# A change to a kernel

A Trainium2 kernel in Tile. Each change is traced through the code before it is run; then its result is given, and at the end why.

## The kernel

This version passes the check below. Parts that the changes do not touch are left out, as marked.

~~~python
from contextlib import ExitStack
import concourse.bass as bass
import concourse.tile as tile
from concourse import mybir
from concourse.masks import make_identity
from concourse._compat import with_exitstack
F32 = mybir.dt.float32
F16 = mybir.dt.float16
BF16 = mybir.dt.bfloat16
I32 = mybir.dt.int32
U16 = mybir.dt.uint16
AF = mybir.ActivationFunctionType
# ... lines 13 to 15 left out
def _bcast_rows(ap, n_part, width, offset=0):
    return bass.AP(tensor=ap.tensor, offset=ap.offset + offset, ap=[[0, n_part], [1, width]])
F32R = mybir.dt.float32r
N = 1250
T = 10
ROWS = [min(128, N - t * 128) for t in range(T)]
PE_ = 125
J = 3
GE = J * PE_
NG = 110
W = 16
NPAD = 1280
def general_arm(tc, out_ctx, x, src, dst, etype, ln_w, w_rel, w_root, conv_bias, wo, w_gat, a_gat, out,
                ident, ones, eps5, eps6, const, wt, xs_full, cnt_raw):
    nc = tc.nc
    ctx = out_ctx
    N, D = x.shape
    E = src.shape[0]
    F = w_root.shape[1]
    P = 125
    T = N // P
    NCH = E // P
    QP = 110
    J = NCH // QP
    U = 8
    KD = D // 128
# ... lines 42 to 44 left out
    FB = [(0, 128), (128, 256), (256, F)]
    xs = [t_[:P] for t_ in xs_full]
    cnt = cnt_raw.bitcast(U16)[:P, :T * 2 * N].rearrange("p (t r n) -> p t r n", t=T, r=2)
    lnw = const.tile([128, KD], F32, name="lnw_g")
    bias = const.tile([P, F], F32, name="bias_g")
    wpool_ctx = ExitStack()
    wo_p = wpool_ctx.enter_context(tc.tile_pool(name="wo_p", bufs=1, side="right"))
    wcat = [w[:, :3 * F] for w in wt]
    wo_sb = wo_p.tile([128, 3, D], F32, name="wo_g")
    with ExitStack() as ec:
        ep = ec.enter_context(tc.tile_pool(name="ep", bufs=1))
        eraw = ep.tile([QP, 3, J * P], I32, name="eraw")
        for i, (a, eng) in enumerate(((dst, nc.sync), (src, nc.scalar), (etype, nc.gpsimd))):
            eng.dma_start(eraw[:, i, :], a.rearrange("(q e) -> q e", q=QP))
        lnw_row = ep.tile([KD, 128], F32, name="lnw_row")
        nc.scalar.dma_start(lnw_row, ln_w.rearrange("(k p) -> k p", p=128))
        nc.scalar.dma_start(bias, _bcast_rows(conv_bias, P, F))
        for t in range(T):
            nc.sync.dma_start(xs[t], x[t * P:(t + 1) * P, :])
        for i, w in enumerate((w_root, w_rel[0], w_rel[1])):
            for k in range(KD):
                nc.scalar.dma_start(wcat[k][:, i * F:(i + 1) * F], w[k * 128:(k + 1) * 128, :])
        for i, (f0, f1) in enumerate(FB):
            nc.gpsimd.dma_start(wo_sb[:f1 - f0, i, :], wo[f0:f1, :])
# ... lines 69 to 71 left out
        nc.vector.scalar_tensor_tensor(
            ef[:, 0], eraw[:, 2, :].rearrange("q (j e) -> q j e", j=J), float(N), dstf,
            op0=ALU.mult, op1=ALU.add,
        )
        nc.vector.tensor_copy(ef[:, 1], eraw[:, 1, :].rearrange("q (j e) -> q j e", j=J))
        meta = ep.tile([P, NCH + U, 2], F32, name="meta")
        nc.vector.memset(meta[:, NCH:, :], -4.0 * N)
# ... lines 79 to 91 left out
        nc.vector.tensor_scalar(chunk_back, chunk_no, -1.0, float(NCH + 1), op0=ALU.mult, op1=ALU.add)
        lo = ep.tile([QP, J], F32, name="lo")
        nc.vector.tensor_reduce(lo, dstf, AX.X, ALU.min)
        nc.vector.tensor_scalar_add(lo, lo, -float(P))
        hi = ep.tile([QP, J], F32, name="hi")
        nc.vector.tensor_reduce(hi, dstf, AX.X, ALU.max)
        hit = ep.tile([QP, T, J], F32, name="hit")
        nc.vector.tensor_tensor(hit, first_node, lo[:, None, :].to_broadcast([QP, T, J]), ALU.is_gt)
        hit2 = ep.tile([QP, T, J], F32, name="hit2")
        nc.vector.tensor_tensor(hit2, first_node, hi[:, None, :].to_broadcast([QP, T, J]), ALU.is_le)
        nc.vector.tensor_mul(hit, hit, hit2)
        ends = ep.tile([QP, 2, T, J], F32, name="ends")
        for i, c in enumerate((chunk_back, chunk_no)):
            nc.vector.tensor_mul(ends[:, i], hit, c[:, None, :].to_broadcast([QP, T, J]))
        ends_q = ep.tile([QP, 2 * T], F32, name="ends_q")
        nc.vector.tensor_reduce(ends_q, ends.rearrange("q i t j -> q (i t) j"), AX.X, ALU.max)
        bounds = ep.tile([1, 2, T], I32, name="bounds")
        with tc.tile_pool(name="eps", bufs=2, space=PSUM) as eps:
            for i in range(2):
                for j in range(J):
                    pt = eps.tile([128, 128], F32, name="pt")
                    nc.tensor.transpose(pt[:P, :QP], ef[:, i, j, :], ident[:QP, :QP])
                    nc.vector.tensor_scalar_add(
                        meta[:, j:NCH:J, i], pt[:P, :QP], -float(N) if i == 0 else 0.0
# ... lines 116 to 124 left out
            nc.vector.tensor_scalar(ends_r[:, 0], ends_r[:, 0], -1.0, float(NCH), op0=ALU.mult, op1=ALU.add)
# ... lines 126 to 128 left out
            nc.tensor.transpose(pt[:, :KD], lnw_row, ident[:KD, :KD])
            nc.vector.tensor_copy(lnw, pt[:, :KD])
# ... lines 131 to 135 left out
        def add_zeros(acc, start):
            for r in range(2):
                for n, (c0, c1) in enumerate(SPLIT):
                    nc.tensor.matmul(acc[:, r, n, :c1 - c0], zeros[:, :128], zeros[:, :c1 - c0],
                                     start=start, stop=not start)
        for t in range(T):
# ... lines 142 to 145 left out
            with tc.For_i(begin, end, U) as c:
                cur = cur_p.tile([P, U, 2], F32, name="cur")
                nc.vector.tensor_copy(cur, meta[:, bass.ds(c, U), :])
                for u in range(U):
# ... lines 150 to 153 left out
                    for r in range(2):
                        for n, (c0, c1) in enumerate(SPLIT):
                            nc.tensor.matmul(acc[:, r, n, :c1 - c0], hot_d[:, r, :], hot_s[:, c0:c1],
                                             start=False, stop=False)
            add_zeros(acc, False)
            for n, (c0, c1) in enumerate(SPLIT):
                nc.vector.tensor_copy(cnt[:, t, 0, c0:c1], acc[:P, 0, n, :c1 - c0])
                nc.scalar.activation(cnt[:, t, 1, c0:c1], acc[:P, 1, n, :c1 - c0], AF.Copy)
    yh = ctx.enter_context(tc.tile_pool(name="yh", bufs=1))
    ps = ctx.enter_context(tc.tile_pool(name="ps", bufs=2, space=PSUM))
# ... lines 164 to 166 left out
    def norm_relu(work, xt):
# ... lines 168 to 173 left out
        nc.scalar.activation(rstd, mv[:, 1:2], AF.Sqrt, bias=eps5[:P], scale=1.0)
        nc.vector.reciprocal(rstd, rstd)
        nmr = small("nmr")
        nc.vector.scalar_tensor_tensor(nmr, mv[:, 0:1], -1.0, rstd, op0=ALU.mult, op1=ALU.mult)
        h = work.tile([P, D], F32, name="h")
        nc.scalar.activation(h, xt, AF.Relu, bias=nmr, scale=rstd)
        return h
    def transposed(work, h, scale):
        hT = work.tile([128, KD, P], F32, name="hT")
        for g in range(KD // 4):
# ... lines 184 to 188 left out
            if scale is None:
                nc.scalar.activation(o, pt[:, :, :P], AF.Copy)
            else:
                nc.vector.tensor_mul(
                    o, pt[:, :, :P], scale[:, 4 * g:4 * g + 4, None].to_broadcast([128, 4, P])
# ... lines 194 to 201 left out
    with tc.tile_pool(name="work1", bufs=1) as work:
        def norms(t, _):
            h = norm_relu(work, xs[t])
            sq = work.tile([P, D], F32, name="sq", bufs=1)
            ssq = small("ssq")
            nc.scalar.activation(sq, h, AF.Square, accum_out=ssq)
            rms = small("rms")
            nc.scalar.activation(rms, ssq, AF.Sqrt, bias=eps6[:P], scale=1.0 / D)
            nc.vector.reciprocal(rms, rms)
            nc.gpsimd.tensor_add(xs[t], xs[t], h)
# ... lines 212 to 215 left out
        def products(t, kept):
            hT, rms = kept
            py = ps.tile([P, 2, 512], F32, name="mm")
            for n in range(2):
                for k in range(KD):
                    nc.tensor.matmul(py[:, n, :HALF], hT[:, k, :], wcat[k][:, n * HALF:(n + 1) * HALF],
                                     start=(k == 0), stop=(k == KD - 1))
            y = yh.tile([P, WY], F32, name=f"y{t}", tag=f"yh{t}")
            ys[t] = y
            nc.vector.scalar_tensor_tensor(y[:, :F], py[:, 0, :F], rms, bias, op0=ALU.mult, op1=ALU.add)
            nc.vector.tensor_scalar(y[:, F:HALF], py[:, 0, F:HALF], rms, None, op0=ALU.mult)
            nc.scalar.activation(y[:, HALF:2 * F], py[:, 1, :2 * F - HALF], AF.Copy, scale=rms)
            nc.scalar.activation(y[:, 2 * F + 1:3 * F + 1], py[:, 1, 2 * F - HALF:HALF], AF.Copy, scale=rms)
# ... lines 229 to 231 left out
    wg = wt
    for k in range(KD):
        nc.sync.dma_start(wg[k], w_gat[k * 128:(k + 1) * 128, :])
    with tc.tile_pool(name="work2", bufs=1) as work:
        def by_src(t, _):
# ... lines 237 to 250 left out
        def means(t, both):
            pm = ps.tile([P, 2, 512], F32, name="mm")
            for r, cs in enumerate(both):
                for s in range(T):
                    nc.tensor.matmul(pm[:, r, :F + 1], cs[:, s, :],
                                     ys[s][:, F + r * (F + 1):F + (r + 1) * (F + 1)],
                                     start=(s == 0), stop=(s == T - 1))
            o = work.tile([P, F], F32, name="o")
            for r in range(2):
                inv = small("inv")
                nc.vector.tensor_scalar_max(inv, pm[:, r, F:F + 1], 1.0)
                nc.vector.reciprocal(inv, inv)
                nc.vector.scalar_tensor_tensor(o, pm[:, r, :F], inv, ys[t][:, :F] if r == 0 else o,
                                               op0=ALU.mult, op1=ALU.add)
            ex = work.tile([P, F], F32, name="ex", bufs=1)
            nc.vector.tensor_scalar_min(ex, o, 0.0)
            nc.scalar.activation(ex, ex, AF.Exp)
            nc.vector.tensor_scalar_add(ex, ex, -1.0)
            nc.vector.scalar_tensor_tensor(o, o, 0.0, ex, op0=ALU.max, op1=ALU.add)
            return o
        def way_back(t, o):
            pt = ps.tile([128, 4, 128], F32, name="tp", bufs=4)
            for i, (f0, f1) in enumerate(FB):
                nc.tensor.transpose(pt[:f1 - f0, i, :P], o[:, f0:f1], ident[:P, :P])
            oT = work.tile([128, 3, P], F32, name="oT", bufs=1)
            nc.vector.tensor_copy(oT[:, :2, :], pt[:, :2, :P])
            nc.vector.tensor_copy(oT[:F - 256, 2, :], pt[:F - 256, 2, :P])
            po = ps.tile([P, 2, 512], F32, name="mm")
            for n in range(2):
                for i, (f0, f1) in enumerate(FB):
                    nc.tensor.matmul(po[:, n, :], oT[:f1 - f0, i, :],
                                     wo_sb[:f1 - f0, i, n * 512:(n + 1) * 512],
                                     start=(i == 0), stop=(i == 2))
            nc.vector.tensor_add(xs[t], xs[t], po.rearrange("p a b -> p (a b)"))
        in_stages(by_src, means, way_back)
    hs = {}
    n_al = const.tile([P, T], F32, name="n_al")
    n_ar = const.tile([P, T], F32, name="n_ar")
    with tc.tile_pool(name="work3", bufs=1) as work:
        a_sb = work.tile([P, 2, D], F32, name="a_sb", bufs=1)
        nc.scalar.dma_start(a_sb.rearrange("p a d -> p (a d)"), _bcast_rows(a_gat, P, 2 * D))
        def product(t, hT):
            ph = ps.tile([P, 2, 512], F32, name="mm")
            for n in range(2):
                for k in range(KD):
                    nc.tensor.matmul(ph[:, n, :], hT[:, k, :], wg[k][:, n * 512:(n + 1) * 512],
                                     start=(k == 0), stop=(k == KD - 1))
            hg = yh.tile([P, D], F32, name=f"h{t}", tag=f"yh{t}")
            hs[t] = hg
            nc.scalar.activation(hg, ph.rearrange("p a b -> p (a b)"), AF.Copy)
            for i, acc in enumerate((n_al, n_ar)):
                scr = work.tile([P, D], F32, name="scr", bufs=1)
                nc.vector.scalar_tensor_tensor(scr, hg, -1.0, a_sb[:, i, :], op0=ALU.mult, op1=ALU.mult,
                                               accum_out=acc[:, t:t + 1])
        in_stages(lambda t, _: norm_relu(work, xs[t]), lambda t, h: transposed(work, h, None), product)
    wpool_ctx.close()
    with tc.tile_pool(name="work4", bufs=1) as work:
        rows = work.tile([P, T, P], F32, name="rows", bufs=1)
        for g0 in range(0, T, 4):
            n = min(4, T - g0)
            pt = ps.tile([128, 4, 128], F32, name="tp", bufs=4)
            for i in range(n):
                nc.tensor.transpose(pt[:P, i, :P], n_al[:, g0 + i:g0 + i + 1].to_broadcast([P, P]),
                                    ident[:P, :P])
            nc.vector.tensor_copy(rows[:, g0:g0 + n, :], pt[:P, :n, :P])
        def weights(s, _):
            cols = slice(s * P, (s + 1) * P)
            c = work.tile([P, T, P], F32, name="c")
            nc.vector.tensor_tensor(c, cnt[:, :, 0, cols], cnt[:, :, 1, cols], ALU.add)
            z = work.tile([P, T, P], F32, name="z")
            nc.vector.tensor_tensor(z, rows[:, s:s + 1, :].to_broadcast([P, T, P]),
                                    n_ar[:, :, None].to_broadcast([P, T, P]), ALU.add)
            nc.vector.scalar_tensor_tensor(z, z, 0.1, z, op0=ALU.mult, op1=ALU.min)
            nc.vector.scalar_tensor_tensor(z, c, 1e30, z, op0=ALU.mult, op1=ALU.min)
            nc.scalar.activation(z, z, AF.Exp)
            nc.vector.tensor_mul(c, c, z)
            return c
        def sums(s, c):
            pp = ps.tile([P, 2, 512], F32, name="mm")
            prs = ps.tile([128, 4, 128], F32, name="tp", bufs=4)
            for t in range(T):
                st, sp = t == 0, t == T - 1
                nc.tensor.matmul(prs[:P, 0, 0:1], c[:, t, :], ones[:P], start=st, stop=sp)
                for n in range(2):
                    nc.tensor.matmul(pp[:, n, :], c[:, t, :], hs[t][:, n * 512:(n + 1) * 512],
                                     start=st, stop=sp)
            inv = small("inv")
            nc.vector.tensor_scalar_add(inv, prs[:P, 0, 0:1], 1e-5)
            nc.vector.reciprocal(inv, inv)
            hp = work.tile([P, D], F32, name="hp")
            nc.vector.tensor_scalar(hp, pp.rearrange("p a b -> p (a b)"), inv, None, op0=ALU.mult)
            ex = work.tile([P, D], F32, name="ex")
            nc.vector.tensor_scalar_min(ex, hp, 0.0)
            nc.scalar.activation(ex, ex, AF.Exp)
            nc.vector.scalar_tensor_tensor(ex, ex, -1.0, xs[s], op0=ALU.add, op1=ALU.add)
            nc.vector.scalar_tensor_tensor(ex, hp, 0.0, ex, op0=ALU.max, op1=ALU.add)
            nc.sync.dma_start(out[s * P:(s + 1) * P, :], ex)
        in_stages(weights, sums)
def fast_arm(tc, ctx, w_root, conv_bias, wo, w_gat, a_gat, out,
             ident, eps5, eps6, lnw, const, wt, wcat, bias, xs, cnt_raw,
             meta, keys, lows, hot_ck, ck, bases, iota_lo, iota_key, iota_ck):
    nc = tc.nc
    D = w_gat.shape[0]
    F = w_root.shape[1]
    KD = D // 128
    HF = F // 2
    FB = [(0, 128), (128, 256)]
# ... lines 358 to 360 left out
    ps = ctx.enter_context(tc.tile_pool(name="ps", bufs=2, space=PSUM))
# ... lines 362 to 364 left out
    def bank(name, dtype=F32):
        return ps.tile([128, 4, 128], dtype, name=name, tag="tp", bufs=3)
    def own_bank(name):
        return ps.tile([128, 4, 128], F32, name=name, tag="own", bufs=1)
    def norm_relu(work, xt, n):
# ... lines 370 to 375 left out
        nc.scalar.activation(rstd[:n], mv[:n, 1:2], AF.Sqrt, bias=eps5[:n], scale=1.0)
        nc.vector.reciprocal(rstd[:n], rstd[:n])
        nmr = small("nmr")
        nc.vector.scalar_tensor_tensor(nmr[:n], mv[:n, 0:1], -1.0, rstd[:n], op0=ALU.mult, op1=ALU.mult)
        h = work.tile([128, D], F32, name="h")
        nc.scalar.activation(h[:n], xt[:n], AF.Relu, bias=nmr[:n], scale=rstd[:n])
        return h
    def transposed(work, h, n, turn):
        hT = work.tile([128, KD, 128], F32, name="hT", bufs=2)
        for g in range(KD // 4):
            pt = bank("tp")
# ... lines 387 to 396 left out
    with ExitStack() as c1:
        hot = c1.enter_context(tc.tile_pool(name="hot", bufs=5))
        work = c1.enter_context(tc.tile_pool(name="work1", bufs=2))
        c1.enter_context(tc.manual_schedule(
            engines={mybir.EngineType.PE, mybir.EngineType.DVE, mybir.EngineType.Activation}))
        los = {}
        def low_hots(q):
            los[q // 2] = hot.tile([PE_, 128, 2 * J], BF16, name="lo", bufs=2)
            nc.vector.tensor_tensor(
                los[q // 2], iota_lo,
                lows[:, q:q + 2, :].rearrange("p q j -> p (q j)")[:, None, :].to_broadcast([PE_, 128, 2 * J]),
                ALU.is_equal,
            )
        def carry_hots(q, q1):
            nc.vector.tensor_tensor(hot_ck[:, q:q1], iota_ck[:, None, :].to_broadcast([PE_, q1 - q, 2 * T]),
                                    ck[:, q:q1, None].to_broadcast([PE_, q1 - q, 2 * T]), ALU.is_equal)
        def chunks():
            for q in range(NG):
# ... lines 415 to 418 left out
                acc = (own_bank if q % 4 == 3 else bank)("acc").rearrange("p a b -> p (a b)")
                a3 = acc[:, :2 * T * W].rearrange("p (c w) -> p c w", w=W)
                if q:
                    last = los[(q - 1) // 2][:, :, ((q - 1) % 2) * J + J - 1]
                    carry = (a3[:, :, 0:1], last, hot_ck[:, q - 1, :, None])
                for j in range(J):
# ... lines 425 to 430 left out
                    if j == J - 1:
                        b = nc.values_load(bases[0:1, q:q + 1], engines=[mybir.EngineType.Activation],
# ... lines 433 to 436 left out
        def some(n):
            for _ in range(n):
                next(chunk, None)
        hs_, hTs, rmss, sts, mvs, rstds, pys, rests_ = {}, {}, {}, {}, {}, {}, {}, {}
        def statistics(t, i):
            n = ROWS[t]
            if i == 0:
                sts[t] = sm.tile([128, 2, 6], F32, name="st")
            nc.vector.bn_stats(sts[t][:n, i, :], xs[t][:n, i * 512:(i + 1) * 512])
            if i == 1:
                mvs[t] = mv = sm.tile([128, 2], F32, name="mv")
                nc.vector.bn_aggr(mv[:n], sts.pop(t)[:n])
                rstds[t] = rstd = small("rstd")
                nc.scalar.activation(rstd[:n], mv[:n, 1:2], AF.Sqrt, bias=eps5[:n], scale=1.0)
        def norm(t):
            n, mv, rstd = ROWS[t], mvs.pop(t), rstds.pop(t)
            nc.vector.reciprocal(rstd[:n], rstd[:n])
            nmr = small("nmr")
            nc.vector.scalar_tensor_tensor(nmr[:n], mv[:n, 0:1], -1.0, rstd[:n], op0=ALU.mult, op1=ALU.mult)
            hs_[t] = h = work.tile([128, D], F32, name="h")
            nc.scalar.activation(h[:n], xs[t][:n], AF.Relu, bias=nmr[:n], scale=rstd[:n])
        def square(t):
            n = ROWS[t]
            sq = work.tile([128, D], F32, name="sq", tag="rest", bufs=1)
            ssq = small("ssq")
            nc.scalar.activation(sq[:n], hs_[t][:n], AF.Square, accum_out=ssq[:n])
            rmss[t] = rms = small("rms")
            nc.scalar.activation(rms[:n], ssq[:n], AF.Sqrt, bias=eps6[:n], scale=1.0 / D)
        def turn(t, g):
            if g == 0:
                hTs[t] = work.tile([128, KD, 128], F32, name="hT", bufs=2), []
            n, pt = ROWS[t], bank("tp")
# ... lines 469 to 472 left out
        def scaled(t, g):
            n, (hT, pts) = ROWS[t], hTs[t]
            for i in range(4):
                k = 4 * g + i
                if g == 0:
                    nc.scalar.activation(hT[:, k, :n], pts[g][:, i, :n], AF.Copy, scale=lnw[:, k:k + 1])
                else:
                    nc.vector.tensor_scalar(hT[:, k, :n], pts[g][:, i, :n], lnw[:, k:k + 1], None, op0=ALU.mult)
        def residual(t):
            n = ROWS[t]
            nc.gpsimd.dma_start(xs[t][:n], hs_.pop(t)[:n], accum_op=ALU.add)
        def first_part(t):
            n, py = ROWS[t], pys[t]
# ... lines 486 to 490 left out
            nc.vector.scalar_tensor_tensor(
                y0[:n].rearrange("p (a b) -> p a b", a=2), py[:n, :, F:F + HF], rms[:n],
                bias[:n].rearrange("p (a b) -> p a b", a=2), op0=ALU.mult, op1=ALU.add,
            )
            nc.scalar.activation(yb[:n, 0, :, :F], py[:n, :, :F], AF.Copy, scale=rms[:n])
            nc.gpsimd.memset(yb[:n, 0, :, F:F + 1], 1.0)
        def second_part(t):
            n, py, yb, rms = ROWS[t], pys.pop(t), ybs[t], rmss.pop(t)
            rest = work.tile([128, D], F32, name="rest", tag="rest", bufs=1)[:, :2 * F].rearrange("p (r f) -> p r f", r=2)
            rests_[t] = rest
            nc.vector.scalar_tensor_tensor(rest[:n], py[:n, :, :F], rms[:n], yb[:n, 0, :, :F],
                                           op0=ALU.mult, op1=ALU.subtract)
            nc.scalar.activation(yb[:n, 1, :, :F], rest[:n], AF.Copy)
        def third_part(t):
            n, rest, yb = ROWS[t], rests_.pop(t), ybs[t]
            nc.vector.tensor_tensor(yb[:n, 2, :, :F], rest[:n], yb[:n, 1, :, :F], ALU.subtract)
# ... lines 507 to 510 left out
        norm(0)
# ... lines 512 to 514 left out
        scaled(0, 0)
        some(1)
        scaled(0, 1)
        done, ahead = 5, 5
        SK = 2 * KD
        for t in range(T):
            pys[t] = ps.tile([128, 2, 512], F32, name="mm")
            for i in range(SK):
                r, k = divmod(i, KD)
                if t:
                    if i == 3:
                        first_part(t - 1)
                    elif i == 7:
                        second_part(t - 1)
                    elif i == 10:
                        third_part(t - 1)
                if i == 6:
                    residual(t)
                if t == 0 and i in (1, 2):
                    statistics(1, i - 1)
                if t == 0 and i == 3:
                    norm(1)
                if t == 0 and i in (5, 7):
                    square(i // 6)
                if t + 2 < T:
                    if i in (6, 9):
                        statistics(t + 2, (i - 6) // 3)
                    elif i == 11:
                        norm(t + 2)
                    elif i == 13:
                        square(t + 2)
                if t + 1 < T:
                    if i in (8, 10):
                        turn(t + 1, i // 10)
                    elif i == 9:
                        scaled(t + 1, 0)
                    elif i == 12:
                        scaled(t + 1, 1)
                nc.tensor.matmul(pys[t][:ROWS[t], r, :F + HF], hTs[t][0][:, k, :ROWS[t]], wcat[k][:, r, :],
                                 start=(k == 0), stop=(k == KD - 1))
                want = min(NG * J, ahead + -(-(NG * J - ahead) * (t * SK + i + 1) // (T * SK - 6)))
                some(want - done)
                done = max(done, want)
        for part in (first_part, second_part, third_part):
            part(T - 1)
# ... lines 560 to 602 stand in the diff
                for s in range(3):
                    f = F + 1 if s == 0 else F
# ... lines 605 to 612 stand in the diff
            nc.vector.scalar_tensor_tensor(o[:n], pm[:n, r, :F], inv[:n], y0s[t][:n] if r == 0 else o[:n],
                                           op0=ALU.mult, op1=ALU.add)
# ... lines 615 to 632 stand in the diff
        nc.vector.tensor_copy(oT[:, :, :n], pt[:, :2, :n])
        rT = work.tile([128, 128], F32R, name="rT")
        copied[t] = nc.vector.tensor_copy(rT[:, :n], pt[:, 2, :n]).ins
        return oT, rT
    def way_back(t, turned_o):
        n = ROWS[t]
        oT, rT = turned_o
        po = ps.tile([128, 2, 512], F32, name="mm")
        for c in range(2):
            cs = slice(c * 512, (c + 1) * 512)
# ... lines 643 to 648 stand in the diff
    score = const.tile([128, 2, T], F32, name="score")
    nc.vector.memset(score, 0.0)
    n_al, n_ar = score[:, 0, :], score[:, 1, :]
    rows = meta[:, D + 2:D + 2 + T * 128].rearrange("p (t n) -> p t n", t=T)
    def three(name):
        pp = ps.tile([128, 2, 512], F32, name="mm")
        return pp, bank(name).rearrange("p a b -> p (a b)")
    def new_h(t):
        hg = yh.tile([128, D + 2], F32, name=f"h{t}", tag=f"yh{t}")
        hs[t] = hg
        return hg.rearrange("p (h c) -> p h c", h=2)
    def scores(t):
        n = ROWS[t]
        ends = hs[t].rearrange("p (h c) -> p h c", h=2)[:n, :, H]
        nc.vector.tensor_copy(score[:n, :, t], ends)
        nc.gpsimd.memset(hs[t][:n, H:H + 1], 1.0)
    def product(t, hT):
        n = ROWS[t]
        pp, p3 = three("p3")
        for i, (c0, c1) in enumerate(CUTS):
            o = pp[:n, i, :c1 - c0] if i < 2 else p3[:n, :c1 - c0]
            for k in range(KD):
                nc.tensor.matmul(o, hT[:, k, :n], wg[k][:, c0:c1], start=(k == 0), stop=(k == KD - 1))
        new_h(t)
        hg = hs[t]
        nc.scalar.activation(hg[:n, :684].rearrange("p (a b) -> p a b", a=2), pp[:n, :, :342], AF.Copy)
        nc.vector.tensor_copy(hg[:n, 684:], p3[:n, :342])
        scores(t)
    slots = [cnt[:, s, 0, :D + 2].bitcast(F32) for s in range(T)] + [meta[:, :H + 1], meta[:, H + 1:D + 2]]
    t1s, t2s, t4s = slots[0:4], slots[4:8], slots[8:12]
    KH = KD // 2
    w11, w12 = ([w2[k][:, i, :] for k in range(KH)] for i in range(2))
    w21, w22 = ([w2[KH + k][:, i, :] for k in range(KH)] for i in range(2))
    def weight_sums(k):
        nc.vector.tensor_tensor(t1s[k], w12[k], w11[k], ALU.subtract)
        nc.vector.tensor_tensor(t2s[k], w22[k], t1s[k], ALU.subtract)
        nc.vector.tensor_tensor(t4s[k], w21[k], t2s[k], ALU.subtract)
    def last_weight_sums():
        for k in range(KH):
            nc.vector.tensor_tensor(w12[k], w22[k], w12[k], ALU.subtract)
    pairs, units = {}, {}
    def turn_first(i):
        p = pairs[i] = dict(a1=turned("a1"))
        h = hs_.pop(2 * i)
        for g in range(2):
            pt = bank("tp")
# ... lines 695 to 701 left out
    def turn_second(i):
        p, n = pairs[i], ROWS[2 * i + 1]
        h = hs_.pop(2 * i + 1)
        p["p2"] = []
        for g in range(2):
            pt = bank("tp")
# ... lines 708 to 712 left out
        p["a2"] = turned("a2")
        nc.scalar.activation(p["a2"][:, 4:, :n], p["p2"][1][:, :, :n], AF.Copy)
        nc.vector.tensor_tensor(p["s1"][:, :, :n], p["p2"][0][:, :, :n], p["a2"][:, 4:, :n], ALU.add)
        nc.vector.tensor_tensor(p["s2"], p["s1"], p["a1"][:, :4, :], ALU.subtract)
    def rest_of_pair(i):
        p, n = pairs[i], ROWS[2 * i + 1]
        nc.vector.tensor_tensor(p["a2"][:, :4, :n], p["a1"][:, :4, :n], p["p2"][0][:, :, :n], ALU.subtract)
        p["s4"] = s4
        nc.vector.tensor_tensor(p["s4"], p["a1"][:, 4:, :], p["s2"], ALU.subtract)
    JS = [(0, 257), (257, H + 1)]
    def seventh(o, a, b, j, start):
        c0, c1 = JS[j]
        for k in range(KH):
            nc.tensor.matmul(o[:a.shape[2], :c1 - c0], a[:, k, :], b[k][:, c0:c1], start=(start and k == 0),
                             stop=(k == KH - 1), skip_group_check=not start)
    def unit(i, j):
        u = units[i, j] = {}
        u["x"] = ps.tile([128, 2, 512], F32, name="mm")
        u["c"] = slice(*JS[j])
# ... lines 732 to 739 left out
    def p2(i, j):
# ... lines 741 to 743 left out
        nc.vector.tensor_tensor(o, o, u["x"][:, 1, :u["m"]], ALU.add)
# ... lines 745 to 752 left out
    def p7(i, j):
        u, p, n = units[i, j], pairs[i], ROWS[2 * i + 1]
        seventh(u["x"][:, 0, :], p["a2"][:, :4, :n], w12, j, False)
        o = p["o"][1][:n, 1, u["c"]]
        nc.scalar.activation(o, u["x"][:n, 0, :u["m"]], AF.Copy)
        nc.vector.tensor_tensor(o, o, u["z"][:n, :u["m"]], ALU.add)
    def p4(i, j):
        u, p, n = units[i, j], pairs[i], ROWS[2 * i + 1]
        seventh(u["x"][:, 0, :], p["a2"][:, 4:, :n], t4s, j, False)
        nc.scalar.activation(p["o"][1][:n, 0, u["c"]], u["x"][:n, 0, :u["m"]], AF.Copy)
    def p3(i, j):
        u, p = units[i, j], pairs[i]
        seventh(u["z"], p["s4"], w22, j, False)
        o = p["o"][0][:, 1, u["c"]]
        nc.vector.tensor_tensor(o, o, u["z"][:, :u["m"]], ALU.add)
    def row(t):
        pt = bank("tp")
        nc.tensor.transpose(pt[:, 0, :], n_al[:, t:t + 1].to_broadcast([128, 128]), ident)
        nc.vector.tensor_copy(rows[:, t, :], pt[:, 0, :])
    def by_dst(s):
        tot = cnt[:, s, 0, :]
        nc.vector.tensor_tensor(tot, tot, cnt[:, s, 1, :], ALU.add)
        nc.sync.dma_start_transpose(cnt[:, s, 1, :].rearrange("p (t n) -> p t n", t=T), tot)
    zs = {}
    def weights(s, t0, t1):
        if s not in zs:
            zs[s] = long_tile("z").rearrange("p (t n) -> p t n", t=T)
        c = cnt[:, s, 1, :].rearrange("p (t n) -> p t n", t=T)[:, t0:t1]
        z = zs[s][:, t0:t1, :]
        nc.vector.tensor_tensor(z, rows[:, s:s + 1, :].to_broadcast([128, t1 - t0, 128]),
                                n_ar[:, t0:t1, None].to_broadcast([128, t1 - t0, 128]), ALU.add)
        nc.vector.scalar_tensor_tensor(z, z, 0.1, z, op0=ALU.mult, op1=ALU.min)
        nc.vector.scalar_tensor_tensor(z, c, 1e30, z, op0=ALU.mult, op1=ALU.min)
        nc.scalar.activation(z, z, AF.Exp)
        nc.vector.tensor_mul(z, c, z)
    def finish(s, inv, parts):
        n = ROWS[s]
        low, high = wt[s % 2], wt[2 + s % 2]
        for p, c0, c1 in parts:
            shape = dict(a=p.shape[1]) if len(p.shape) == 3 else None
            lo, hi = low[:n, c0:c1], high[:n, c0:c1]
            if shape:
                lo, hi = (v.rearrange("p (a b) -> p a b", **shape) for v in (lo, hi))
            nc.vector.tensor_scalar(lo, p, inv[:n], 0.0, op0=ALU.mult, op1=ALU.min)
            nc.scalar.activation(hi, p, AF.Relu, scale=inv[:n])
        lo, hi = low[:n, :D + 1], high[:n, :D + 1]
        low, high = (v[:n].rearrange("p (h c) -> p h c", h=2)[:, :, :H] for v in (low, high))
        nc.scalar.activation(lo, lo, AF.Exp)
# ... lines 801 to 815 stand in the diff
        def inverse(rowsum):
            inv = small("inv")
            nc.vector.tensor_scalar_add(inv[:n], rowsum, 1e-5)
            nc.vector.reciprocal(inv[:n], inv[:n])
            return inv
        if s < T - 1:
            pp, p3 = three("p3")
            for t in range(T):
                for i, (c0, c1) in enumerate(CUTS):
                    c1 = min(c1, D + 1)
                    o = pp[:n, i, :c1 - c0] if i < 2 else p3[:n, :c1 - c0]
                    nc.tensor.matmul(o, z[:ROWS[t], t, :n], hs[t][:ROWS[t], c0:c1], start=(t == 0),
# ... lines 828 to 864 stand in the diff
    with tc.issue_after(copied[T - 1]):
# ... lines 866 to 872 stand in the diff
    s12 = work.tile([128, 2, KH, 128], F32, name="s12", tag="wo4")
    s4 = long_tile("s4")[:, :KH * 128].rearrange("p (k n) -> p k n", k=KH)
    turn_first(1)
    norm(3)
    product(1, hTs.pop(1))
    last_weight_sums()
    turn_second(1)
    rest_of_pair(1)
    order = [(i, j) for i in range(1, T // 2) for j in range(2)]
    p1(*order[0])
    for (i, j), after in zip(order, order[1:] + [None]):
        p2(i, j)
        p6(i, j)
        if j == 1 and i + 1 < T // 2:
            norm(2 * i + 2)
            turn_first(i + 1)
            norm(2 * i + 3)
        p5(i, j)
        p7(i, j)
        if after:
            p1(*after)
            if j == 1:
                turn_second(i + 1)
        p4(i, j)
        p3(i, j)
        if j == 1:
            if after:
                rest_of_pair(i + 1)
            for t in (2 * i, 2 * i + 1):
                scores(t)
            for t in range(0 if i == 1 else 2 * i, 2 * i + 2):
                row(t)
            if i == T // 2 - 2:
                weights(0, 0, T - 2)
    weights(0, T - 2, T)
    weights(1, 0, T)
    for s in range(T):
        if s >= 1 and s + 1 < T:
            weights(s + 1, 0, T)
        sums(s)
@with_exitstack
def gnn_kernel(
    ctx: ExitStack,
    tc: tile.TileContext,
# ... lines 917 to 924 left out
    wo: bass.AP,
    w_gat: bass.AP,
    a_gat: bass.AP,
    out: bass.AP,
):
    nc = tc.nc
    D = x.shape[1]
    F = w_root.shape[1]
    HF = F // 2
    KD = D // 128
    assert x.shape[0] == N and NG * GE == src.shape[0] and HF * 2 == F
    const = ctx.enter_context(tc.tile_pool(name="const", bufs=1))
    big = ctx.enter_context(tc.tile_pool(name="big", bufs=1))
# ... lines 938 to 945 left out
    lnw = const.tile([128, KD], F32, name="lnw")
    nc.scalar.activation(lnw[:, 0:1], eps5, AF.Sqrt)
    bias = const.tile([128, F], F32, name="bias")
    meta = const.tile([128, 2376], F32, name="meta")
    parts, at = [], 0
    for size in (NG * J, NG * J // 2, NG * T, 3 * 128, T * W, T, NG, NG + 1):
        parts.append(meta[:PE_, at:at + size])
# ... lines 953 to 958 left out
    info = parts[7][0:1].bitcast(I32)
    xs = [big.tile([128, D], F32, name=f"x{t}", tag=f"x{t}") for t in range(T)]
    cnt_raw = big.tile([128, 2 * T * NPAD], F16, name="cnt")
    wt = [big.tile([128, D + 2], F32, name=f"w{k}") for k in range(KD)]
    wcat = [w[:, :3 * F].rearrange("p (r f) -> p r f", r=2) for w in wt]
    with ExitStack() as ec:
        ep = ec.enter_context(tc.tile_pool(name="ep", bufs=1))
        eps = ec.enter_context(tc.tile_pool(name="eps", bufs=2, space=PSUM))
        eraw = ep.tile([NG, 3, GE], I32, name="eraw")
        for i, (a, eng) in enumerate(((dst, nc.sync), (src, nc.scalar), (etype, nc.gpsimd))):
            eng.dma_start(eraw[:, i, :], a.rearrange("(q e) -> q e", q=NG))
        lnw_row = ep.tile([KD, 128], F32, name="lnw_row")
        nc.scalar.dma_start(lnw_row, ln_w.rearrange("(k p) -> k p", p=128))
        nc.scalar.dma_start(bias, _bcast_rows(conv_bias, 128, F))
        def load_x(t):
            nc.sync.dma_start(xs[t][:ROWS[t]], x[t * 128:t * 128 + ROWS[t], :])
        load_x(0)
        for k in range(KD):
            ks = slice(k * 128, (k + 1) * 128)
# ... lines 978 to 991 left out
        nc.vector.tensor_scalar(end, ident[:NG, NG - 1:NG], N - 4096.0, 4096.0, op0=ALU.mult, op1=ALU.add)
# ... lines 993 to 1000 left out
        last = ep.tile([NG, 1], F32, name="last")
        nc.vector.tensor_reduce(last, dstf, AX.X, ALU.max)
        last2 = ep.tile([NG, 1], F32, name="last2")
        nc.vector.tensor_reduce(last2, dstf[:, :GE - PE_], AX.X, ALU.max)
        after = ep.tile([NG, 1], F32, name="after")
        nc.vector.tensor_tensor(after, pn[:NG], end, ALU.add)
        step = ep.tile([NG, 1], F32, name="step")
        nc.vector.tensor_tensor(step, after, first, ALU.subtract)
        odd = ep.tile([NG, 1], F32, name="odd")
        nc.vector.tensor_scalar(odd, last, first, float(W), op0=ALU.subtract, op1=ALU.is_ge)
        nc.vector.scalar_tensor_tensor(odd, step, float(W), odd, op0=ALU.is_gt, op1=ALU.add)
        nc.vector.scalar_tensor_tensor(odd, last, after, odd, op0=ALU.is_gt, op1=ALU.add)
        nc.vector.scalar_tensor_tensor(odd, last2, after, odd, op0=ALU.is_ge, op1=ALU.add)
        pf = eps.tile([1, 128], F32, name="pf", bufs=1)
        nc.tensor.transpose(pf[:, :NG], first, ident[:NG, :NG])
        po = eps.tile([1, 1], F32, name="po", bufs=1)
        nc.tensor.matmul(po, odd, ones[:NG], start=True, stop=True)
# ... lines 1018 to 1020 left out
        nc.vector.tensor_tensor(info[:, NG:], po, info_f, ALU.add)
        tile_of = ep.tile([NG, GE], I32, name="tile_of")
        nc.vector.tensor_scalar(tile_of, eraw[:, 1, :], 7, None, op0=ALU.logical_shift_right)
        low_i = ep.tile([NG, GE], I32, name="low_i")
        nc.vector.tensor_scalar(low_i, eraw[:, 1, :], 127, None, op0=ALU.bitwise_and)
# ... lines 1026 to 1028 left out
        nc.vector.scalar_tensor_tensor(block, tile_of, 2.0, eraw[:, 2, :], op0=ALU.mult, op1=ALU.add)
        nc.vector.tensor_scalar(dstf, dstf, first, None, op0=ALU.subtract)
        key = ep.tile([NG, GE], F32, name="key")
        nc.vector.scalar_tensor_tensor(key, block, float(W), dstf, op0=ALU.mult, op1=ALU.add)
        nc.vector.tensor_scalar_add(block[:, GE - PE_:], block[:, GE - PE_:], 1.0)
        carry = ep.tile([NG, PE_], F32, name="carry")
        nc.vector.scalar_tensor_tensor(carry, dstf[:, GE - PE_:], step, block[:, GE - PE_:],
                                       op0=ALU.is_equal, op1=ALU.mult)
# ... lines 1037 to 1048 left out
        nc.tensor.transpose(pw[:, 0, :KD], lnw_row, ident[:KD, :KD])
        nc.scalar.activation(lnw, pw[:, 0, :KD], AF.Copy)
    n_odd = nc.values_load(info[0:1, NG:NG + 1], min_val=0, max_val=4 * NG + N)
    with tc.If(n_odd == 0) as which:
        with ExitStack() as arm:
            fast_arm(tc, arm, w_root, conv_bias, wo, w_gat, a_gat, out, ident, eps5, eps6, lnw, const,
                     wt, wcat, bias, xs, cnt_raw, meta, keys, lows, hot_ck, ck, info, iota_lo, iota_key, iota_ck)
    with which.Else():
        with ExitStack() as arm:
            general_arm(tc, arm, x, src, dst, etype, ln_w, w_rel, w_root, conv_bias, wo, w_gat, a_gat, out,
                        ident, ones, eps5, eps6, const, [w[:, :D] for w in wt], xs, cnt_raw)
# ... lines 1060 to 1062 left out
def kernel(**inputs):
# ... lines 1064 to 1070 left out
    for name in _INS:
        a = _np.ascontiguousarray(inputs[name])
        arrays[f"in_{name}_dram"] = a
        args.append(nc.dram_tensor(f"in_{name}_dram", a.shape, _mybir.dt.from_np(a.dtype), kind="ExternalInput").ap())
    for i, (shape, dtype) in enumerate(_OUTS):
        dt = _mybir.dt.from_np(_np.dtype(dtype))
        args.append(nc.dram_tensor(f"out_{i}_dram", shape, dt, kind="ExternalOutput").ap())
# ... lines 1078 to 1082 left out
~~~

## The check

Each version is built for the chip and then run in the instruction-level simulator with its race detector on. The run must end, and the outputs must be finite and agree with the reference within bounds. A version can fail by a data race, a semaphore race, a deadlock, NaN or inf, wrong values, a read of memory that it has not written, or a refusal by the build. The simulator fills memory that was never written with NaN and refuses most reads of bytes that still belong to an earlier tile. Tile gives a tile its slot at its first write; tiles of one tag take their slots in the order in which the code first writes them, while other ready work may be reordered; a deadlock over slots is found when the kernel is built. The race detector takes semaphore waits and drains, with what follows from them, as order. Queue order serves between TensorE's matmuls and transposes, except in the row-tile case below; on another engine it does not order a compute instruction's write after an earlier compute instruction's read, whatever the distance. It also counts as data races, when nothing orders them, two engines on one PSUM bank and 32-partition quadrant, reads included; two matmuls from different row tiles of one tiling mode into one bank and quadrant; and two Pool instructions in which different Q7 cores both read or both write the same 16 partitions, the cores being counted from each operand's start partition. A wait on an engine's compute instruction covers its earlier compute instructions. Most reads of SBUF or PSUM bytes last written under another tensor's name are refused, padding included.

## Change 1, to the kernel above

~~~diff
--- before.py
+++ after.py
@@ -560,43 +560,46 @@
     wg = wt
     H = D // 2
     w2 = [w.rearrange("p (h c) -> p h c", h=2) for w in wg]
-    for k in range(KD):
-        nc.sync.dma_start(w2[k][:, :, :H], w_gat[k * 128:(k + 1) * 128, :].rearrange("p (h c) -> p h c", h=2))
     work = ctx.enter_context(tc.tile_pool(name="work2", bufs=1))
     def long_tile(name):
         return work.tile([128, T * 128], F32, name=name, tag="z", bufs=2)
     def turned(name):
         return work.tile([128, KD, 128], F32, name=name, tag="hT", bufs=2)
     wo_of = [long_tile("wo")[:, :D], long_tile("wo")[:, :D]]
-    for (f0, f1), w in zip(FB, wo_of):
-        nc.scalar.dma_start(w, wo[f0:f1, :])
     FR = F - 256
     rest_w = work.tile([128, D], F32, name="rest_w", tag="h")
     nc.gpsimd.memset(rest_w, 0.0)
-    for i in range(4):
-        nc.scalar.dma_start(rest_w[32 * i:32 * i + FR], wo[256:F, :])
-    high_w = turned("high_w").rearrange("p k n -> p (k n)")
-    nc.vector.tensor_scalar(high_w.bitcast(I32), rest_w.bitcast(I32), -4096, None, op0=ALU.bitwise_and)
-    wo4 = work.tile([128, D], F32R, name="wo4")
-    nc.vector.tensor_copy(wo4, high_w)
-    for i in (1, 3):
-        p = slice(32 * i, 32 * i + 32)
-        nc.vector.tensor_tensor(wo4[p], rest_w[p], high_w[p], ALU.subtract)
     rests = [meta[:, D + 128 * i:D + 128 * i + 128].rearrange("p (a b) -> p a b", a=4) for i in range(2)]
     nc.gpsimd.memset(meta[:, D:D + 256], 0.0)
     os2 = [meta[:, 288 * i:288 * i + F] for i in range(2)]
     a_of = [turned("a").rearrange("p k n -> p (k n)") for _ in range(2)]
+    def load_weights(k):
+        nc.sync.dma_start(w2[k][:, :, :H], w_gat[k * 128:(k + 1) * 128, :].rearrange("p (h c) -> p h c", h=2))
     for i in range(2):
-        nc.scalar.dma_start(a_of[i], _bcast_rows(a_gat, 128, D, offset=i * D))
-    def score_columns(k):
-        for i in range(2):
-            scr = work.tile([128, D], F32, name="scr", tag="h")
-            nc.vector.scalar_tensor_tensor(scr.rearrange("p (h c) -> p h c", h=2), w2[k][:, :, :H], -1.0,
-                                           a_of[i].rearrange("p (h c) -> p h c", h=2), op0=ALU.mult,
-                                           op1=ALU.mult, accum_out=w2[k][:, i, H:])
+        nc.sync.dma_start(a_of[i], _bcast_rows(a_gat, 128, D, offset=i * D))
+    for k in range(2):
+        load_weights(k)
+    for (f0, f1), w in zip(FB, wo_of):
+        nc.sync.dma_start(w, wo[f0:f1, :])
+    for i in range(4):
+        nc.sync.dma_start(rest_w[32 * i:32 * i + FR], wo[256:F, :])
+    for k in range(2, KD):
+        load_weights(k)
+    high_w = turned("high_w").rearrange("p k n -> p (k n)")
+    wo4 = work.tile([128, D], F32R, name="wo4")
+    def split_rest():
+        nc.vector.tensor_scalar(high_w.bitcast(I32), rest_w.bitcast(I32), -4096, None, op0=ALU.bitwise_and)
+        nc.vector.tensor_copy(wo4[:64], high_w[:64])
+        nc.vector.tensor_tensor(wo4[64:], rest_w[64:], high_w[64:], ALU.subtract)
+    def score_column(k, i):
+        scr = work.tile([128, D], F32, name="scr", tag="h")
+        nc.vector.scalar_tensor_tensor(scr.rearrange("p (h c) -> p h c", h=2), w2[k][:, :, :H], -1.0,
+                                       a_of[i].rearrange("p (h c) -> p h c", h=2), op0=ALU.mult,
+                                       op1=ALU.mult, accum_out=w2[k][:, i, H:])
     def means(t):
         n = ROWS[t]
         pm = ps.tile([128, 2, 512], F32, name="mm")
+        o = os2[t % 2]
         for r in range(2):
             for h in range(T):
                 k = ROWS[h]
@@ -605,8 +608,6 @@
                     nc.tensor.matmul(pm[:n, r, :f], cnt[:k, h, r, t * 128:t * 128 + n],
                                      ybs[h][:k, s, r, :f],
                                      start=(h == 0 and s == 0), stop=(h == T - 1 and s == 2))
-        o = os2[t % 2]
-        for r in range(2):
             inv = small("inv")
             nc.vector.tensor_scalar_max(inv[:n], pm[:n, r, F:F + 1], 1.0)
             nc.vector.reciprocal(inv[:n], inv[:n])
@@ -615,18 +616,22 @@
         ex = bias
         nc.vector.tensor_scalar_min(ex[:n], o[:n], 0.0)
         nc.scalar.activation(ex[:n], ex[:n], AF.Exp)
+        return o
+    def elu(t, o):
+        n = ROWS[t]
+        ex = bias
         nc.vector.tensor_scalar_add(ex[:n], ex[:n], -1.0)
         nc.vector.scalar_tensor_tensor(o[:n], o[:n], 0.0, ex[:n], op0=ALU.max, op1=ALU.add)
-        return o
+        r = rests[t % 2]
+        last = o[:n, None, 256:F].to_broadcast([n, 2, FR])
+        high, low = r[:n, 0::2, :FR], r[:n, 1::2, :FR]
+        nc.vector.tensor_scalar(high.bitcast(I32), last.bitcast(I32), -4096, None, op0=ALU.bitwise_and)
+        nc.vector.tensor_tensor(low, last, high, ALU.subtract)
     copied = {}
     def turn_back(t, o):
         n = ROWS[t]
         pt = bank("tp")
         r = rests[t % 2]
-        last = o[:n, None, 256:F].to_broadcast([n, 2, FR])
-        nc.vector.tensor_scalar(r[:n, :2, :FR].bitcast(I32), last.bitcast(I32), -4096, None,
-                                op0=ALU.bitwise_and)
-        nc.vector.tensor_tensor(r[:n, 2:, :FR], last, r[:n, :2, :FR], ALU.subtract)
         for i, a in enumerate((o[:n, :128], o[:n, 128:256], r[:n].rearrange("p a b -> p (a b)"))):
             nc.tensor.transpose(pt[:, i, :n], a, ident[:n, :n])
         oT = meta[:, 576:832].rearrange("p (a b) -> p a b", a=2)
@@ -643,6 +648,9 @@
             for i in range(2):
                 nc.tensor.matmul(po[:n, c, :], oT[:, i, :n], wo_of[i][:, cs], start=(i == 0), stop=False)
             nc.tensor.matmul(po[:n, c, :], rT[:, :n], wo4[:, cs], start=False, stop=True)
+        return po
+    def add_back(t, po):
+        n = ROWS[t]
         nc.vector.tensor_add(xs[t][:n], xs[t][:n], po[:n].rearrange("p a b -> p (a b)"))
     CUTS = [(0, 342), (342, 684), (684, D + 2)]
     hs = {}
@@ -801,15 +809,15 @@
         nc.gpsimd.tensor_add(high, high, xs[s][:n].rearrange("p (h c) -> p h c", h=2))
         nc.vector.scalar_tensor_tensor(lo, lo, -1.0, hi, op0=ALU.add, op1=ALU.add)
         nc.sync.dma_start(out[s * 128:s * 128 + n, :].rearrange("p (h c) -> p h c", h=2), low)
-    def finish_last(s, inv, p, h0, h1, c0, c1):
+    def finish_last(s, inv, p, h, c1):
         n = ROWS[s]
-        lo, hi = (w[:n].rearrange("p (h c) -> p h c", h=2)[:, h0:h1, c0:c1] for w in (wt[s % 2], wt[2 + s % 2]))
-        nc.vector.tensor_scalar(lo, p, inv[:n], 0.0, op0=ALU.mult, op1=ALU.min)
-        nc.scalar.activation(lo, lo, AF.Exp)
+        c = slice(0, c1) if c1 > H // 2 else slice(H - c1, H)
+        lo, hi, x = (w[:n].rearrange("p (h c) -> p h c", h=2)[:, h, c] for w in (wt[s % 2], wt[2 + s % 2], xs[s]))
+        nc.scalar.activation(lo, p, AF.Exp, scale=inv[:n])
         nc.vector.tensor_scalar(hi, p, inv[:n], 0.0, op0=ALU.mult, op1=ALU.max)
-        nc.vector.tensor_add(hi, hi, xs[s][:n].rearrange("p (h c) -> p h c", h=2)[:, h0:h1, c0:c1])
-        nc.vector.scalar_tensor_tensor(lo, lo, -1.0, hi, op0=ALU.add, op1=ALU.add)
-        nc.sync.dma_start(out[s * 128:s * 128 + n, :].rearrange("p (h c) -> p h c", h=2)[:, h0:h1, c0:c1], lo)
+        nc.vector.tensor_add(hi, hi, x)
+        nc.vector.scalar_tensor_tensor(lo, lo, 1.0, hi, op0=ALU.min, op1=ALU.add)
+        nc.sync.dma_start(out[s * 128:s * 128 + n, :].rearrange("p (h c) -> p h c", h=2)[:, h, c], lo)
     def sums(s):
         n = ROWS[s]
         z = zs.pop(s)
@@ -828,37 +836,48 @@
                                      stop=(t == T - 1))
             finish(s, inverse(pp[:n, 1, H - 342:H - 341]), [(pp[:n, :, :342], 0, 684), (p3[:n, :341], 684, D + 1)])
         else:
-            QH = 384
-            for i, (h0, h1, c0, c1) in enumerate([(1, 2, 0, QH), (0, 1, 0, QH), (0, 2, QH, H)]):
-                p = bank("p3").rearrange("p a b -> p (a b)")
-                o = p[:n, :QH + 1] if i == 0 else p[:n, :(h1 - h0) * (c1 - c0)]
+            nc.gpsimd.tensor_scalar_add(xs[s][:n], xs[s][:n], -1.0)
+            for i, (h0, c1) in enumerate([(1, 384), (0, H), (1, 128)]):
+                o = bank("p3").rearrange("p a b -> p (a b)")[:n, :c1 + (i == 0)]
                 for t in range(T):
-                    h = hs[t][:ROWS[t]]
-                    cols = h[:, H:H + 1 + QH] if i == 0 else h.rearrange("p (h c) -> p h c", h=2)[:, h0:h1, c0:c1]
-                    nc.tensor.matmul(o, z[:ROWS[t], t, :n], cols, start=(t == 0), stop=(t == T - 1))
+                    c = h0 * (H + 1) + (H - c1 if i == 2 else 0) - (i == 0)
+                    nc.tensor.matmul(o, z[:ROWS[t], t, :n], hs[t][:ROWS[t], c:c + o.shape[1]], start=(t == 0),
+                                     stop=(t == T - 1))
                 if i == 0:
                     inv = inverse(o[:, 0:1])
                     o = o[:, 1:]
-                finish_last(s, inv, o.rearrange("p (h c) -> p h c", h=h1 - h0), h0, h1, c0, c1)
+                finish_last(s, inv, o, h0, c1)
     os_, oTs, hTs = {}, {}, {}
     def norm(t):
         hs_[t] = norm_relu(work, xs[t], ROWS[t])
     def turn(t):
         hTs[t] = transposed(work, hs_.pop(t), ROWS[t], 0)
     hs_ = {}
-    for i in range(T):
-        os_[i] = means(i)
-        if 0 < i <= KD:
-            score_columns(i - 1)
-        if i >= 2:
-            way_back(i - 2, oTs.pop(i - 2))
-        if i >= 1:
-            oTs[i - 1] = turn_back(i - 1, os_.pop(i - 1))
-        if i == KD:
-            norm(0)
+    columns = [(k, i) for k in range(KD) for i in range(2)]
+    def some_columns(n):
+        for _ in range(n):
+            if columns:
+                score_column(*columns.pop(0))
+    with tc.manual_schedule(
+            engines={mybir.EngineType.PE, mybir.EngineType.DVE, mybir.EngineType.Activation}):
+        for i in range(T):
+            os_[i] = means(i)
+            if i >= 2:
+                po = way_back(i - 2, oTs.pop(i - 2))
+            some_columns(1)
+            elu(i, os_[i])
+            if i >= 1:
+                oTs[i - 1] = turn_back(i - 1, os_.pop(i - 1))
+            if i >= 2:
+                add_back(i - 2, po)
+            if i == 1:
+                split_rest()
+            else:
+                some_columns(2 if i == 0 else 1)
+        norm(0)
     turn(0)
     norm(1)
-    way_back(T - 2, oTs.pop(T - 2))
+    add_back(T - 2, way_back(T - 2, oTs.pop(T - 2)))
     oTs[T - 1] = turn_back(T - 1, os_.pop(T - 1))
     turn(1)
     norm(2)
@@ -866,7 +885,7 @@
         for s in range(T):
             by_dst(s)
     product(0, hTs.pop(0))
-    way_back(T - 1, oTs.pop(T - 1))
+    add_back(T - 1, way_back(T - 1, oTs.pop(T - 1)))
     with tc.issue_after(copied[T - 1]):
         for k in range(KH):
             weight_sums(k)
~~~

### Trace

1. Hunks in diff order.
- Hunk 1 (560): the w_gat, wo, rest_w and a_gat loads all move to nc.sync, a_of first. high_w = turned("high_w") is now created after a_of. Its write moves into split_rest. The wo4 layout becomes high in partitions 0-63, low in 64-127. score_columns(k) becomes score_column(k, i). Tags touched: "hT" (bufs=2), "h", "z", wo4. In means, o is taken earlier.
- Hunk 2 (605): inv and the o update move inside the r loop of the matmuls; PSUM tag "mm".
- Hunk 3 (615): means ends at Exp. elu is new and writes rests as high in blocks 0, 2 and low in blocks 1, 3.
- Hunk 4 (643): way_back returns po; add_back does the add into xs[t].
- Hunks 5, 6 (801, 828): finish_last takes one half h, with ELU rewritten; xs[T-1] gets -1 on gpsimd; three column pieces through bank("p3"). The main loop goes under manual_schedule for PE, DVE, Activation, with some_columns and split_rest at i == 1.
- Hunk 7 (866): the last way_back is wrapped in add_back.

2. Tiles of tag "hT" in work2. `turned` is `work.tile([128, KD, 128], F32, name=name, tag="hT", bufs=2)`, so two slots. Before the change the write order was high_w, a_of[0], a_of[1]. high_w was read by the copy into wo4 and the two subtracts, all traced before the a_of loads, and none of them needed a_of. Its slot freed and a_of[1] took it.
After the change the first writes are `nc.sync.dma_start(a_of[i], _bcast_rows(...))` for i = 0, 1. They take both slots. high_w is first written in split_rest: `nc.vector.tensor_scalar(high_w.bitcast(I32), rest_w.bitcast(I32), -4096, ...)`. It needs a slot that a_of[0] or a_of[1] gives up after its last reader.

3. Last readers of a_of. D = 1024 (two bn_stats halves of 512, po of 2×512), so KD = 8 and `columns` has 16 entries: (0,0), (0,1), (1,0), ..., (7,1). Running the loop:
- i = 0: 1 + 2 columns: (0,0), (0,1), (1,0).
- i = 1: 1 column, (1,1), then split_rest. Four columns are done.
- i = 2: (2,0), (2,1). i = 4: (4,0), (4,1). i = 7: (7,0), (7,1).
- i = 8, 9: the list is empty.
The count is 3 + 1 + 6×2 = 16. a_of[0] is last read by (7,0) and a_of[1] by (7,1), both at i = 7. At split_rest, each tile still has six readers traced later.

4. Tiles of tag "h". `rest_w = work.tile([128, D], F32, name="rest_w", tag="h")` and `scr = work.tile(..., tag="h")` give no bufs, and work2 is `tile_pool(name="work2", bufs=1)`. One slot. rest_w is written first, by `nc.gpsimd.memset(rest_w, 0.0)`. Its readers are the bitwise_and and the subtract in split_rest. Before the change those readers came before every scr. Now the first scr, in score_column(0, 0) at i = 0, is written while rest_w still has readers to come.

5. Can reordering resolve steps 2-4? Follow the dependencies alone, without queue order.
- score_column(0,0) writes scr and needs the "h" slot. That slot frees only after rest_w's readers in split_rest finish.
- split_rest's first instruction reads rest_w and writes high_w, so it needs an "hT" slot.
- An "hT" slot frees only after all eight score_column(k, 0), or all eight score_column(k, 1), have run.
- Every score_column writes a scr of tag "h".
The chain returns to its start. The a_of tiles are written before high_w in code order, and tiles of one tag are first written in that order, so high_w cannot take a slot ahead of them. rest_w likewise precedes the first scr. No order of ready work breaks the cycle. The DVE order under manual_schedule adds a second one: split_rest at i = 1 stands ahead of columns (2,0)..(7,1), which it needs finished. A deadlock over slots is found when the kernel is built.

6. Split layout, briefly. rests blocks are now [hi, lo, hi, lo]; after the transpose they are rT partitions 0-31, 32-63, 64-95, 96-127. wo4 is [hi, hi, lo, lo] from `tensor_copy(wo4[:64], high_w[:64])` and `tensor_tensor(wo4[64:], rest_w[64:], high_w[64:], subtract)`. The products are hi·hi, lo·hi, hi·lo, lo·lo, all four terms. The subtract's two SBUF inputs both start at partition 64, which is what the Trainium skill (VectorE: DVE Perf Modes) asks of two SBUF inputs. Columns FR..31 of each block are zero from `memset(meta[:, D:D + 256], 0.0)`.

7. means and elu. The DVE read of `pm[:n, 0, ...]` can overlap matmuls into `pm[:n, 1, ...]`; each r slice is 512 fp32, a separate bank. `ex = bias` is written in means(i) and consumed in elu(i) within the same trip, before means(i+1) rewrites it. elu(i) writes rests[i % 2] while turn_back(i-1) reads rests[(i-1) % 2], the other half. The "mm" tag holds pm(i) and po(i-2) together: two tiles for bufs=2, and add_back(i-2) releases po before means(i+1) and way_back(i-1).

8. Last-tile pieces, H = 512, hs row of 1026.
- i = 0: h0 = 1, c1 = 384: c = 513 - 1 = 512, width 385, the ones column plus half 1 columns 0..383. finish_last uses slice(0, 384).
- i = 1: c = 0, width 512, half 0 in full, one bank exactly.
- i = 2: c = 513 + 384 = 897, width 128, ending at 1025. slice(384, 512) matches.
All 1024 output columns are covered once.

9. ELU in finish_last. The result is min(exp(v), 1) + max(v, 0) + (x - 1), with v = p·inv. min(exp(v), 1) equals exp(min(v, 0)), so the value matches the old form. Exp now sees the positive side unclamped; v is a weighted mean of hs entries and overflow would need v above about 88, which the input sizes, not printed, would decide. ScalarE and VectorE now both read p in one bank; the Trainium skill (PSUM — Partial Sum Buffer) counts that as a collision unless ordered, and Tile serializes same-bank pairs of two engines within a tile. The -1 on xs[T-1] follows its earlier readers by tracked dependency.

10. Weighing. The slot cycle of step 5 between tags "h" (one slot, rest_w against scr) and "hT" (two slots, a_of against high_w) holds on every schedule. It sits in fast_arm, which is traced whichever branch the data takes, so it is met at build time. The possible Exp overflow of step 9 would come only during a run. The forecast is a deadlock reported when the kernel is built.

Verdict before the run: it deadlocks (chance of passing: 4 in 100).

### Result

The version deadlocked.

~~~text
DeadlockException: Deadlock detected!
Tile scr_3502 (needed by I-3503, InstTensorScalarPtr from kernel.py::596) is waiting for a slot of tag 'h' of pool 'work2' (bufs=1); all of that tag's slots are held by rest_w_3404.
If the tiles on a line above must be live at the same time, raise bufs= for their tag or give some of them another tag.
  line 1097, in kernel: with _tile.TileContext(nc) as tc:
~~~

## Trying a fix

Step 5 found this cycle. The message names its "h" side: scr_3502, first written by score_column, waits for rest_w_3404 in the single slot. A repair needs split_rest before every column and high_w outside "hT"; idle columns of meta supply that without another tile.

~~~diff
--- before.py
+++ after.py
@@ -586,5 +586,5 @@
     for k in range(2, KD):
         load_weights(k)
-    high_w = turned("high_w").rearrange("p k n -> p (k n)")
+    high_w = meta[:, D + 256:2 * D + 256]
     wo4 = work.tile([128, D], F32R, name="wo4")
     def split_rest():
@@ -865,4 +865,6 @@
             if i >= 2:
                 po = way_back(i - 2, oTs.pop(i - 2))
+            if i == 0:
+                split_rest()
             some_columns(1)
             elu(i, os_[i])
@@ -871,8 +873,5 @@
             if i >= 2:
                 add_back(i - 2, po)
-            if i == 1:
-                split_rest()
-            else:
-                some_columns(2 if i == 0 else 1)
+            some_columns(2 if i == 0 else 1)
         norm(0)
     turn(0)
~~~

With split_rest ahead of the first scr, rest_w frees "h", and the two a_of tiles alone hold "hT" until their columns end at i = 7. high_w covers columns 1280 to 2303 of the 2376 in meta, clear of os2, oT and rests; rows comes later. The risks are an unprinted use of that range or a second fault hidden by the deadlock. Neither shows in the printed lines, so a pass is likely. Chance of passing: 83 in 100.

The patched version passed the check.

The run confirms that the build finds slots and the check passes; neither edit was tested alone, and it was not run on a chip. The patch cures the fault and keeps the moved loads. It gives up columns ahead of `split_rest`, which now holds them behind `rest_w`'s loads. "A repair needs split_rest before every column and high_w outside "hT"" is too strong: by the slot rules, a separate tag for `scr` in place of the first, or a third slot of "hT" in place of the second, would also break the cycle, if SBUF has room. In the patched loop `a_of[0]` is last read by (7,0) at i = 6; only `a_of[1]` is held until i = 7. The printed lines do show an earlier use of the range that `high_w` takes: the sizes of `parts` add up to 2370 columns of `meta`, for tables of the first half, so the range is idle only after their last reads, some of which stand in left-out lines.

## Why change 1 failed

The deciding rule, whose first half is in the check's statement: a tile gets its slot at its first write, and that slot is freed only after its last access, read or write, which for `rest_w` is its last reader. So a reader that must free one tag's slot cannot itself wait for a slot that later users of the first tag must free. Here the order that `manual_schedule` keeps on DVE already closes a loop on "h" alone: the first `scr` stands ahead of `split_rest`, whose reads must end before `rest_w` gives up the slot. In the earlier kernel, the readers of `rest_w` and `high_w` stood before every `scr` and before the `a_of` loads.

On a chip. The build stops while the instructions are being ordered, so no program exists and nothing reaches a chip.

The trace in hindsight. One detail of step 1 is false: the `w_gat` loads did not move to `nc.sync`, since they were issued there before the change and only their place in the order changed. Steps 3 and 4 and the first cycle of step 5 decide the case and hold. The second cycle of step 5 asks too much, since `high_w` needs one "hT" slot and (7,0) frees one without (7,1); the step also misses the loop on "h" alone in the DVE order. The message names only the "h" wait; the "hT" wait stands on the code, and the patched version has no cycle through either. Step 9's overflow doubt had no part in the deadlock. Step 6 rested on an unprinted `FR` of at most 32. The patch leaves those lines as they are, so neither made that run fail; which arm these inputs take is not printed.

To carry over. When a change moves the readers of a tile later, or its first write past other tiles of the same tag, list for each tag the tiles live at once against `bufs`. Then check whether the reader that frees a slot itself waits for a slot of another tag, or stands in a fixed engine order behind the write that waits for that slot.
